# A change to a kernel

A Trainium2 kernel in raw Bass. Each change is traced through the code before it is run; then its result is given, and at the end why.

## The inputs

From the reference program:

~~~python
kernel_name = 'mk_conv_attn_hybrid_d2_conv_nhwc512_r4_e9dcb6'
~~~

The reference program's inputs, by name, type and shape:

~~~text
x: float32 [8, 48, 48, 128]
L0_conv_W_in: float32 [128, 512]
L0_conv_conv_k: float32 [3, 3, 1, 256]
L0_conv_W_xproj: float32 [256, 40]
L0_conv_W_dt: float32 [8, 256]
L0_conv_b_dt: float32 [256]
L0_conv_A_log: float32 [16]
L0_conv_Dskip: float32 [256]
L0_conv_W_dtN: float32 [256, 16]
L0_conv_b_dtN: float32 [16]
L0_conv_ln_g: float32 [256]
L0_conv_ln_b: float32 [256]
L0_conv_W_out: float32 [256, 128]
L0_conv_b_out: float32 [128]
L1_attn_norm_gamma: float32 [128]
L1_attn_w_qkv: float32 [384, 128]
L1_attn_w_out: float32 [128, 128]
L1_attn_out_gamma: float32 [128]
L1_ffn_Wg: float32 [128, 8]
L1_ffn_W1: float32 [8, 128, 384]
L1_ffn_W2: float32 [8, 384, 128]
L1_ffn_W3: float32 [8, 128, 384]
L1_ffn_b3: float32 [8, 384]
~~~

## The kernel

This version passes the check below. Parts that the changes do not touch are left out, as marked.

~~~python
from contextlib import ExitStack
import numpy as np
import concourse.bass as bass
from concourse import mybir
ALU = mybir.AluOpType
ACT = mybir.ActivationFunctionType
AX = mybir.AxisListType
F32 = mybir.dt.float32
BF16 = mybir.dt.bfloat16
U32 = mybir.dt.uint32
I32 = mybir.dt.int32
P = 128
B, H, W, D = 8, 48, 48, 128
L = H * W
DI, NS, RK = 256, 16, 8
HV = DI // P
T = 384
ROWS = T // W
NC = L // T
TT = T // P
NT = L // P
JB = P // NS
NB = DI // JB
QD = 4
# ... lines 25 to 36 stand in the diff
NSC = TOP * NT
TILE0, TILE_STEP, GATHER0 = NSC + 9, 3, 179
GB_ROWS = 6
UIN = 4
WS = 3
LOAD_LEAD = 8
LAG = 3
HS = 8
def constants():
    eye = np.eye(P, dtype=np.float32)
    idx = np.arange(P)
# ... lines 48 to 55 stand in the diff
    running = np.broadcast_to(np.tile((np.arange(NT) > 0).astype(np.float32), NE), (P, NE * NT))
# ... lines 57 to 63 stand in the diff
        def sb(name, shape, dt=F32):
            return ctx.enter_context(nc.sbuf_tensor(name, shape, dt))
        def psum(name):
            return ctx.enter_context(nc.psum_tensor(name, [P, 512], F32))
        eye, group, heads, mean = (sb(n, [P, P]) for n in ("eye", "group", "heads", "mean"))
# ... lines 69 to 75 stand in the diff
        w_b, w_c, w_n = (sb(n, [P, HV, P]) for n in ("w_b", "w_c", "w_n"))
        w_dtn = sb("w_dtn", [P, HV, NS])
        w_dt = sb("w_dt", [RK, DI])
        w_out = sb("w_out", [P, HV, D])
# ... lines 80 to 83 left out
        out_gamma = sb("out_gamma", [P, D])
        w_gate = sb("w_gate", [P, NE])
        w_exp = sb("w_exp", [P, WS, 3 * F + MF])
        b_dt, d_skip, ln_g, ln_b = (vecs[:, 2 * k:2 * k + 2] for k in range(4))
        b_dtn, decay_rate, eps_ln, norm_gamma = (vecs[:, k:k + 1] for k in (8, 9, 10, 11))
# ... lines 89 to 95 left out
        xc = sb("xc", [P, 3, HV, T])
        z_tmp = sb("z_tmp", [P, HV, T])
        sz = sb("sz", [P, 2, HV, T])
# ... lines 99 to 110 stand in the diff
        carry = sb("carry", [P, NB])
        prod = sb("prod", [P, HS, T])
        y = sb("y", [P, HV, T])
        y_sq = sb("y_sq", [P, HV, T])
# ... lines 115 to 128 left out
        owner = big_k[:, NE * NT * 7:NE * NT * 7 + NU * NE].rearrange("p (u e) -> p u e", e=NE)
        tile_expert, expert_of = sb("tile_expert", [P, NU]), sb("expert_of", [P, NU], I32)
        pos, row_of = sb("pos", [P, TOP, NT]), sb("row_of", [P, NSC], I32)
# ... lines 132 to 140 stand in the diff
        class Sem:
            def __init__(self, name, per, unit=1, first=0):
                self.sem = ctx.enter_context(nc.semaphore(name))
                self.per, self.unit, self.first = per, unit, first
            def at(self, i, k):
# ... lines 146 to 178 stand in the diff
            b, k = aux_of[name]
            return aux_free[b].sem, aux_free[b].at(i, k)
        def full(i, name):
            b, k = aux_of[name]
            return aux_full[b].sem, aux_full[b].at(i, k + 1)
        def read(i, name):
            b, k = aux_of[name]
            return aux_free[b].sem, aux_free[b].at(i, k + 1)
        def fills(name):
            return aux_full[aux_of[name][0]].sem
        def frees(name):
            return aux_free[aux_of[name][0]].sem
# ... lines 191 to 197 left out
        SC = NB * NC
        s_const = Sem("s_const", 0)
        s_half = Sem("s_half", 0)
        s_clear, s_setup, s_rate = Sem("s_clear", 0), Sem("s_setup", 0), Sem("s_rate", 0)
        s_x, s_xlast = Sem("s_x", 1, 16 * (NC - 1)), Sem("s_xlast", 1, 16)
        s_norm = Sem("s_norm", 1)
# ... lines 204 to 216 stand in the diff
        s_y = Sem("s_y", 2 * NC)
        s_ysq = Sem("s_ysq", NC)
# ... lines 219 to 234 left out
        s_added = Sem("s_added", TOP, first=1)
# ... lines 236 to 246 left out
        s_out = Sem("s_out", 1, 16, first=16)
# ... lines 248 to 252 left out
        u_in, u_t, u_out = tiles[:, 0:UIN], tiles[:, UIN:UIN + 3], tiles[:, UIN + 3:2 * UIN + 3]
# ... lines 254 to 259 stand in the diff
        PAIR = -4
        assert TILE0 + TILE_STEP * (NPAIR - 1) + PAIR + 2 < GATHER0 <= SC
        block = ctx.enter_context(nc.Block())
        n_const = 0
        N_INIT = 16 * -(-NU // NT)
        @block.sync
        def _(sp):
            nonlocal n_const
            loads = [
# ... lines 269 to 276 stand in the diff
                (w_dtn[:, :, :], a["w_dtn"].rearrange("(h p) n -> p h n", p=P)),
# ... lines 278 to 280 left out
                (w_qkv[:, :], a["w_qkv"]), (w_proj[:, :], a["w_proj"]), (out_gamma[:, :], a["out_gamma"].broadcast_to([P, D])),
                (w_gate[:, :], a["w_gate"]),
            ]
# ... lines 284 to 296 stand in the diff
                if u == 1:
                    sp.wait_ge(s_added.sem, s_added.at(j, 0))
                if u >= UIN:
                    sp.wait_ge(*full(j, f"pair{u - UIN}"))
                sp.dma_start(u_in[:, u % UIN, :], rows_in[P * u:P * u + P, :]).then_inc(s_uload[u % UIN].sem, 16)
            def store_tile(j, u):
                sp.wait_ge(*read(j, f"pair{u + LAG}"))
                sp.dma_start(rows_out[P * u:P * u + P, :], u_out[:, u % UIN, :]).then_inc(s_ostore[u % UIN].sem, 16)
# ... lines 305 to 312 stand in the diff
                                load_tile(j, u)
                        if tile_at(k, TILE_STEP * LAG + PAIR + 2) is not None:
                            store_tile(j, tile_at(k, TILE_STEP * LAG + PAIR + 2))
            sp.wait_ge(s_clear.sem, N_CLEAR)
            zeros = rows_in.rearrange("(k p) d -> p k d", p=P)
            for k in range(0, NU, NT):
                n = min(NT, NU - k)
                sp.dma_start(zeros[:, k:k + n, :], big_u[:, 0:n, :]).then_inc(s_init.sem, 16)
            sp.wait_ge(s_init.sem, N_INIT)
# ... lines 322 to 326 left out
        def _(pool):
# ... lines 328 to 331 left out
            pool.wait_ge(s_clear.sem, N_CLEAR)
# ... lines 333 to 370 left out
        def _(pe):
# ... lines 372 to 374 left out
            def transposes(i, names, src):
                for g, name in enumerate(names):
                    pe.wait_ge(*free(i, name))
# ... lines 378 to 385 left out
            def group_norm(i):
                for k, name in enumerate(("gm", "gv")):
                    pe.wait_ge(*free(i, name))
                    pe.wait_ge(s_gn.sem, s_gn.at(i, k + 1))
                    pe.matmul(aux(name)[:, 0:1], group[:, :], gmv[:, 2 * k:2 * k + 1], start=True, stop=True).then_inc(fills(name), 1)
            def halves(i, name, lhs, rhs, rows=P, inputs=()):
                pe.wait_ge(*free(i, name))
                for x in other_bank(name, *inputs):
                    pe.wait_ge(*read(i, x))
# ... lines 395 to 397 left out
            def conv(i, c, hf, tap):
                use = f"conv{hf}{c}"
                if tap == 0:
                    pe.wait_ge(*free(i, use))
                dy, dx = tap // 3, tap % 3
                ins = pe.matmul(aux(use)[:, 0:T], w_conv[:, tap, P * hf:P * hf + P],
# ... lines 404 to 410 stand in the diff
                if name[:2] == "dt" and name[-1] in "01":
                    for x in other_bank(use, f"dtr{c}"):
                        pe.wait_ge(*read(i, x))
                    ins = pe.matmul(aux(use)[:, 0:T], w_dt[:, P * hf:P * hf + P], dt_r[:, :], start=True, stop=True)
                elif name[0] == "z":
# ... lines 416 to 425 stand in the diff
                ins.then_inc(fills(use), 1)
            def fold_quad(i, c, m):
# ... lines 428 to 430 left out
                pe.wait_ge(s_prod.sem, s_prod.at(i, NB * c + QD * (m + 1)))
# ... lines 432 to 435 left out
            def beside(i, c, n):
# ... lines 437 to 441 left out
                for name, at, dc in BESIDE:
                    if at == n and 0 <= c + dc < NC and dc != 2:
                        if dc == 1:
                            project(i, c + 1, name)
# ... lines 446 to 466 stand in the diff
            def finish(i, c, name):
                use = f"{name}{c}"
                pe.wait_ge(*free(i, use))
                if name == "mean":
# ... lines 471 to 475 left out
                if name != "out":
                    src = y if name == "mean" else y_sq
# ... lines 478 to 485 left out
                ins.then_inc(fills(use), 1)
            def attend_project(i):
                names = [f"xnT{g}" for g in range(NC)]
                for g, name in enumerate(names):
                    pe.wait_ge(s_xn.sem, s_xn.at(i, g + 1))
                    pe.wait_ge(*free(i, name))
# ... lines 492 to 500 left out
                for g in range(NT // 2):
# ... lines 502 to 505 left out
                    for k in range(2):
                        lhs = big_t[:, P * (2 * g + k):P * (2 * g + k + 1)]
# ... lines 508 to 588 left out
            def first(i, lo, hi):
# ... lines 590 to 630 left out
            for k in range(SC):
# ... lines 632 to 638 stand in the diff
            act.wait_ge(s_setup.sem, N_SETUP)
            act.wait_ge(s_half.sem, 1)
            act.wait_ge(s_init.sem, N_INIT)
            act.activation(y_rs[:, 0:1], decay_rate, ACT.Exp).then_inc(s_rate.sem, 1)
            act.wait_ge(s_rate.sem, 1)
            act.activation(decay_rate, y_rs[:, 0:1], ACT.Copy, scale=-1.0).then_inc(s_rate.sem, 1)
# ... lines 645 to 658 left out
            def evacuate(i, name, dst, src, func=ACT.Copy, **kw):
                act.wait_ge(*full(i, name))
                act.activation(dst, src, func, **kw).then_inc(frees(name), 1)
            roots = [0]
            def root(j, buf):
# ... lines 664 to 666 left out
                act.activation(buf, buf, ACT.Exp, scale=-0.5).then_inc(s_root.sem, 1)
# ... lines 668 to 672 left out
            def load_last(i, before):
                act.wait_ge(*read(before, f"out{NC - 1}"))
                load(i, [NC - 1])
            def store(j):
                act.wait_ge(s_added.sem, s_added.at(j, TOP))
                act.dma_start(a["out"][bass.ds(j, 1)].rearrange("o (k p) d -> p (o k) d", p=P), acc).then_inc(s_out.sem, 16)
# ... lines 679 to 682 left out
            def group_norm(i):
                group_var = gmv[:, 5:6]
                act.wait_ge(*read(i, "gv"))
                link(i, act.activation(group_var, group_var, ACT.Ln))
                act.activation(group_var, group_var, ACT.Exp, scale=-0.5).then_inc(s_groot.sem, 1)
# ... lines 688 to 693 stand in the diff
                    act.wait_ge(s_prod.sem, s_prod.at(i, NB * (c - 1)))
# ... lines 695 to 707 stand in the diff
                    act.wait_ge(*read(i, f"dt1{c}"))
                    link(i, act.activation(dt_tmp[:, :, :], dt[:, :, :], ACT.Abs))
                elif k == 1:
                    link(i, act.activation(dt_tmp[:, :, :], dt_tmp[:, :, :], ACT.Exp, scale=-1.0))
                else:
                    act.activation(dt_tmp[:, :, :], dt_tmp[:, :, :], ACT.Ln, bias=1.0).then_inc(s_dtl.sem, 1)
            def tanh_z(i, c, hf):
                if c >= 1 and hf == 0:
# ... lines 716 to 734 stand in the diff
            def inverse_root(i, c, k):
                if k == 0:
                    evacuate(i, f"var{c}", y_rs[:, :], aux(f"var{c}")[:, 0:T], ACT.Ln, bias=eps_ln)
                else:
                    act.wait_ge(*read(i, f"var{c}"))
                    act.activation(y_rs[:, :], y_rs[:, :], ACT.Exp, scale=-0.5).then_inc(s_yrs.sem, 1)
            def affine(i, c):
                act.wait_ge(s_yn.sem, s_yn.at(i, c + 1))
                for hf in range(HV):
                    ins = act.activation(y[:, hf, :], y[:, hf, :], ACT.Identity, bias=ln_b[:, hf:hf + 1], scale=ln_g[:, hf:hf + 1])
# ... lines 745 to 754 stand in the diff
                    softplus(i, c, n - 6)
                if n == 13:
# ... lines 757 to 766 stand in the diff
                    tanh_z(i, c, 0)
# ... lines 768 to 776 left out
            def weights(j, k):
                u = tile_at(k, -3)
# ... lines 779 to 785 stand in the diff
            def experts(j, k):
                u = tile_at(k, 0)
                if u is not None:
                    act.wait_ge(*full(j, f"h{u}"))
                    if u >= 2:
                        act.wait_ge(*read(j, f"g{u - 2}"))
                    act.activation(silu[:, u % 2, :], aux(f"h{u}")[:, 0:F], ACT.Tanh, scale=0.5).then_inc(s_htanh.sem, 1)
                v = tile_at(k, PAIR + 1, NPAIR)
                if v is not None:
# ... lines 795 to 797 left out
                    act.wait_ge(*full(j, name))
                    if v < NU:
                        ins = act.activation(u_t[:, v % 3, :], aux(name)[:, 0:P], ACT.Copy)
                    if u >= 0:
                        ins = act.activation(u_out[:, u % UIN, :], aux(name)[:, P:2 * P], ACT.Copy)
                    ins.then_inc(frees(name), 1)
            def scan(i, c, j, following):
                for n in range(NB):
# ... lines 806 to 813 stand in the diff
                        act.wait_ge(*read(i, f"out{NC - 2}"))
# ... lines 815 to 832 left out
            def attend_project(i):
# ... lines 834 to 837 left out
                act.wait_ge(s_out.sem, s_out.at(i, 0))
                for g in range(NT // 2):
# ... lines 840 to 846 stand in the diff
                act.wait_ge(s_qsub.sem, s_qsub.at(i, 1))
                act.activation(qv[:, 0], qv[:, 0], ACT.Exp).then_inc(s_qexp.sem, 1)
# ... lines 849 to 857 left out
            def route(i):
# ... lines 859 to 862 left out
                act.activation(gw[:, 0, :], gw[:, 0, :], ACT.Exp).then_inc(s_topexp.sem, 1)
# ... lines 864 to 868 left out
            def first(i, lo, hi):
# ... lines 870 to 930 left out
            act.wait_ge(s_out.sem, 16 * (B + 1))
        @block.vector
        def _(dve):
            dve.wait_ge(s_const.sem, n_const)
            for k, (dst, src) in enumerate(((w_b, w_xp[:, :, RK:RK + NS]), (w_c, w_xp[:, :, RK + NS:RK + 2 * NS]), (w_n, w_dtn[:, :, :]))):
                for hf in range(HV):
                    dve.tensor_copy(dst[:, hf, :].rearrange("p (n j) -> p n j", j=JB),
                                    src[:, hf, :].unsqueeze(2).broadcast_to([P, NS, JB])).then_inc(s_setup.sem, 1)
            taps = state[:, 0:6, :].rearrange("p s t -> p (s t)").rearrange("p (k d) -> p k d", d=DI)
# ... lines 940 to 946 stand in the diff
            count = [0, 0]
# ... lines 948 to 955 left out
            def turn(i):
                for g in range(NC):
                    dve.wait_ge(*read(i, f"xT{g}"))
                    ins = dve.bn_stats(gst[:, g, :], gx[:, 1 + ROWS * g:1 + ROWS * g + ROWS, 1:1 + W])
                    link(i, ins)
            def group_norm(i):
                part = gst[:, :, :].rearrange("p g (s k) -> p (g s) k", k=3)
# ... lines 963 to 971 left out
                dve.wait_ge(*full(i, "gm"))
                dve.tensor_copy(gmv[:, 4:5], aux("gm")[:, 0:1]).then_inc(frees("gm"), 1)
                dve.wait_ge(*read(i, "gm"))
                link(i, dve.tensor_tensor(gmv[:, 3:4], gmv[:, 0:1], gmv[:, 4:5], ALU.subtract))
                dve.scalar_tensor_tensor(out=gmv[:, 2:3], in0=gmv[:, 3:4], scalar=gmv[:, 3:4], in1=gmv[:, 1:2],
                                         op0=ALU.mult, op1=ALU.add).then_inc(s_gn.sem, 1)
                dve.wait_ge(*full(i, "gv"))
                dve.tensor_scalar(gmv[:, 5:6], aux("gv")[:, 0:1], 1e-5, None, ALU.add).then_inc(frees("gv"), 1)
                dve.wait_ge(s_groot.sem, s_groot.at(i, 1))
                link(i, dve.scalar_tensor_tensor(out=gmv[:, 6:7], in0=gmv[:, 4:5], scalar=-1.0, in1=gmv[:, 5:6],
                                                 op0=ALU.mult, op1=ALU.mult))
# ... lines 983 to 1006 stand in the diff
                    dve.wait_ge(s_tanh.sem, s_tanh.at(i, 2 * c + hf + 1))
                    dve.scalar_tensor_tensor(out=sz[:, c % 2, hf, :], in0=z_tmp[:, hf, :], scalar=1.0, in1=aux(use)[:, 0:T],
                                             op0=ALU.add, op1=ALU.mult).then_inc(frees(use), 1)
            def skip(i, c, hf):
                dve.wait_ge(s_fold.sem, s_fold.at(i, NB // QD * c + 4 * (hf + 1)))
                dve.scalar_tensor_tensor(out=y[:, hf, :], in0=xc[:, c % 3, hf, :], scalar=d_skip[:, hf:hf + 1], in1=ps_y[:, 0:T],
                                         op0=ALU.mult, op1=ALU.add).then_inc(s_y.sem, 1)
            def finish(i, c, n):
# ... lines 1015 to 1017 left out
                if n == 8:
                    use = f"mean{c}"
                    dve.wait_ge(*full(i, use))
                    dve.wait_ge(s_y.sem, s_y.at(i, 2 * c + 2))
                    dve.tensor_tensor(y[:, :, :], y[:, :, :], both(aux(use)[:, 0:T]), ALU.subtract).then_inc(frees(use), 1)
                if n == 15:
                    dve.wait_ge(s_yrs.sem, s_yrs.at(i, c + 1))
                    dve.wait_ge(*read(i, f"mean{c}"))
# ... lines 1026 to 1029 left out
                if n == 22:
                    use = f"out{c}"
                    dve.wait_ge(*full(i, use))
                    tok = slice(TT * c, TT * c + TT)
                    dve.tensor_tensor(t1[:, tok, :].rearrange("p k d -> p (k d)"), aux(use)[:, 0:T],
# ... lines 1035 to 1047 stand in the diff
                    if j is not None:
                        experts(j, k)
# ... lines 1050 to 1063 stand in the diff
                        s0 = n % HS - QD + 1
                        link(i, dve.tensor_copy(carry[:, n - QD + 1:n + 1], state[:, s0:s0 + QD, T - 1]))
# ... lines 1066 to 1072 left out
            def stats(i, k, src, twice=False):
# ... lines 1074 to 1083 left out
                dve.tensor_scalar(r1[:, :], mv[:, :, 1], 1e-5, None, ALU.add).then_inc(s_var.sem, 1)
                roots[0] += 1
                dve.wait_ge(s_root.sem, s_root.at(i, roots[0]))
                if twice:
                    tie(i, dve.tensor_tensor(r2[:, :], mv[:, :, 1], r1[:, :], ALU.mult))
                    tie(i, dve.tensor_tensor(r2[:, :], r2[:, :], r1[:, :], ALU.mult))
                    dve.tensor_scalar(r2[:, :], r2[:, :], 1e-5, None, ALU.add).then_inc(s_var.sem, 1)
# ... lines 1091 to 1095 left out
            def normalise(i, k, src, dst):
                dve.wait_ge(s_coef.sem, s_coef.at(i, k + 1))
                for g in range(NC):
                    for t in range(TT * g, TT * g + TT):
                        ins = dve.tensor_scalar(dst[:, t, :], src[:, t, :], r1[:, t:t + 1], nb[:, t:t + 1], ALU.mult, ALU.add)
                    ins.then_inc(s_xn.sem, 1)
            def attend_start(i):
                dve.wait_ge(*read(i, f"out{NC - 1}"))
                stats(i, 0, t1, twice=True)
# ... lines 1105 to 1115 stand in the diff
                dve.wait_ge(s_kexp.sem, s_kexp.at(i, 1))
                tie(i, dve.reciprocal(k_col[:, 3:4], k_col[:, 1:2]))
                dve.wait_ge(s_qexp.sem, s_qexp.at(i, 1))
                tie(i, dve.tensor_reduce(q_sum[:, :], q, AX.X, ALU.add))
                tie(i, dve.reciprocal(q_max[:, :], q_sum[:, :]))
                dve.tensor_tensor(q, q, q_max[:, :].unsqueeze(2).broadcast_to([P, NT * NH, DH]), ALU.mult).then_inc(s_q.sem, 1)
                dve.wait_ge(*full(i, "ctx"))
                dve.tensor_tensor(ctx_t[:, :], aux("ctx")[:, 0:D], heads[:, :], ALU.mult).then_inc(frees("ctx"), 1)
# ... lines 1124 to 1130 stand in the diff
                normalise(i, 1, ao, ao)
                dve.wait_ge(s_xn.sem, s_xn.at(i, 2 * NC))
                tie(i, dve.tensor_tensor(ao, ao, out_gamma[:, :].unsqueeze(1).broadcast_to([P, NT, D]), ALU.mult))
                tie(i, dve.tensor_tensor(acc, t1[:, :, :], ao, ALU.add))
            def route(i):
                stats(i, 2, acc)
                normalise(i, 2, acc, big_u)
                dve.wait_ge(*full(i, "logit"))
# ... lines 1139 to 1141 left out
                ins.then_inc(frees("logit"), 1)
                dve.wait_ge(*read(i, "logit"))
                dve.tensor_tensor(gw[:, 0, :], top[:, :, 1], top[:, :, 0], ALU.subtract).then_inc(s_top.sem, 1)
# ... lines 1145 to 1211 left out
            def first(i, lo, hi):
# ... lines 1213 to 1246 left out
            route(j)
            sort(j)
# ... lines 1249 to 1255 stand in the diff
    from concourse import mybir as _mybir
    from concourse.bass_utils import run_bass_kernel_spmd as _run
    v = {k: _np.asarray(x) for k, x in v.items()}
    s, t, f = "L0_conv_", "L1_attn_", "L1_ffn_"
    halves = lambda x: x.reshape(HV, P).T
# ... lines 1261 to 1283 left out
~~~

## The check

Each version is built for the chip and then run in the instruction-level simulator with its race detector on. The run must end, and the outputs must be finite and agree with the reference within bounds. A version can fail by a data race, a semaphore race, a deadlock, NaN or inf, wrong values, a read of memory that it has not written, or a refusal by the build. The simulator fills memory that was never written with NaN and refuses most reads of bytes that still belong to an earlier tile.

## Change 1, to the kernel above

~~~diff
--- before.py
+++ after.py
@@ -25,12 +25,13 @@
 NH, DH = 8, 16
 NE, F = 8, 384
 MF = F // P
-PARTS = 3
-N_CLEAR, N_SETUP = 4, 17
+N_CLEAR, N_SETUP = 4, 16
 ACT_STEPS, DVE_STEPS = (13, 4), (63, 58)
+GROUPS = NC * NB // QD
+XS = 3
 BESIDE = (("dtr", 0, 1), ("dt0", 2, 1), ("dt1", 4, 1), ("C", 6, 1), ("mean", 8, -1), ("B", 10, 1), ("var", 12, -1),
           ("conv0", 13, 2), ("dtN", 17, 1), ("out", 21, -1), ("conv1", 23, 2), ("z0", 26, 1), ("z1", 28, 1))
-CONV_AT = ((13, 13, 13, 14, 14, 15, 15, 16, 16), (23, 23, 23, 24, 24, 24, 25, 25, 25))
+CONV_AT = ((13, 13, 13, 14, 14, 14, 15, 15, 15), (23, 23, 23, 24, 24, 24, 25, 25, 25))
 FOLD_LAG = 3
 TOP = 2
 NU = (TOP * L + NE * (P - 1)) // P
@@ -48,8 +49,6 @@
     group = (idx[:, None] // 4 == idx[None, :] // 4).astype(np.float32) / 4
     heads = (idx[:, None] // DH == idx[None, :] // DH).astype(np.float32)
     mean = np.full((P, P), 1.0 / DI, np.float32)
-    r = np.arange(32 * PARTS) % 32
-    copy = np.stack([(r[:, None] == JB * b + idx[None, :] % JB) for b in range(4)], 1)
     fold = np.stack([(JB * b + idx[:, None] % JB == np.arange(32)[None, :]) for b in range(4)], 1)
     iota = np.broadcast_to(np.arange(NU, dtype=np.float32), (P, NU))
     before = (idx[:, None] < idx[None, :]).astype(np.float32)
@@ -57,7 +56,7 @@
     return {
         "eye": eye, "group": group, "heads": heads, "mean": mean, "iota": np.ascontiguousarray(iota), "before": before,
         "full": np.ones((P, P), np.float32), "running": np.ascontiguousarray(running),
-        "copy": np.ascontiguousarray(copy.astype(np.float32)), "fold": np.ascontiguousarray(fold.astype(np.float32)),
+        "fold": np.ascontiguousarray(fold.astype(np.float32)),
     }
 def build(nc, a):
     with ExitStack() as ctx:
@@ -69,7 +68,6 @@
         before, full_ones = sb("before", [P, P]), sb("full_ones", [P, P])
         iota, running = sb("iota", [P, NU]), sb("running", [P, NE, NT])
         fold = sb("fold", [P, 4, 32])
-        copy = sb("copy", [32 * PARTS, 4, P], BF16)
         w_conv = sb("w_conv", [P, 9, DI])
         w_z = sb("w_z", [P, DI])
         w_xp = sb("w_xp", [P, HV, RK + 2 * NS])
@@ -99,12 +97,9 @@
         dt = sb("dt", [P, HV, T])
         dt_tmp = sb("dt_tmp", [P, HV, T])
         dt_r = sb("dt_r", [RK, T])
-        parts = sb("parts", [P, PARTS, HV, T], BF16)
-        rest = sb("rest", [P, HV, T])
-        x_stack = sb("x_stack", [32 * PARTS, 2, HV * QD, T], BF16)
-        dt_stack = sb("dt_stack", [32 * PARTS, 2, HV * QD, T], BF16)
+        x_rep = sb("x_rep", [P, XS, QD, T])
+        dt_rep = sb("dt_rep", [P, XS, QD, T])
         b_rep = sb("b_rep", [P, T])
-        db_rep = sb("db_rep", [P, 2, T])
         c_rep = sb("c_rep", [P, 2, T])
         inflow = sb("inflow", [P, 2, T])
         state = sb("state", [P, HS, T])
@@ -132,9 +127,9 @@
         where = sb("where", [P, NT, NE], U32)
         place = sb("place", [P, NT, NE])
         gw = sb("gw", [P, 4, NT])
-        ps_dt = [psum(n) for n in ("ps_dt0", "ps_dt1")]
-        ps_x, ps_y = psum("ps_x"), psum("ps_y")
-        ps_main, ps_h, ps_g, ps_sum = (psum(n) for n in ("ps_main", "ps_h", "ps_g", "ps_sum"))
+        ps_decay = [psum(n) for n in ("ps_decay0", "ps_decay1")]
+        ps_db = [psum(n) for n in ("ps_db0", "ps_db1")]
+        ps_y, ps_main, ps_h, ps_g = (psum(n) for n in ("ps_y", "ps_main", "ps_h", "ps_g"))
         class Next:
             def __init__(self, j, ahead=1):
                 self.j, self.ahead = j, ahead
@@ -146,33 +141,34 @@
                 if isinstance(i, Next):
                     return i.j * (self.per * self.unit) + (self.first + (i.ahead * self.per + k) * self.unit)
                 return i * (self.per * self.unit) + (self.first + k * self.unit)
-        banks = [ps_main, ps_h, ps_g, ps_sum]
-        MAIN, HB, GB, SB = range(4)
+        banks = [ps_main, ps_h, ps_g]
+        MAIN, HB, GB = range(3)
         scan_uses = [f"xT{g}" for g in range(NC)] + ["gm", "gv"]
         scan_uses += [f"conv{hf}0" for hf in range(HV)]
-        scan_uses += [f"{name}0" for name, n, dc in BESIDE if dc == 1 and n < 15]
+        scan_uses += [f"{name}0" for name, n, dc in BESIDE if name != "dtN" and dc == 1 and n < 15]
         scan_uses += [f"conv{hf}1" for hf in range(HV)]
-        scan_uses += [f"{name}0" for name, n, dc in BESIDE if dc == 1 and n >= 15]
+        scan_uses += [f"{name}0" for name, n, dc in BESIDE if name != "dtN" and dc == 1 and n >= 15]
         for c in range(NC):
-            scan_uses += [f"{name}{c + dc}" for name, n, dc in BESIDE if 0 <= c + dc < NC]
+            scan_uses += [f"{name}{c + dc}" for name, n, dc in BESIDE if name != "dtN" and 0 <= c + dc < NC]
         scan_uses += [f"{name}{NC - 1}" for name, n, dc in BESIDE if dc == -1]
         attn_uses = [f"xnT{g}" for g in range(NC)] + [f"kT{g}" for g in range(NC)] + [f"qv{g}" for g in range(NT // 2)]
         attn_uses += [f"ek{g}" for g in range(NC)] + ["ctx", "ctx2"] + [f"qT{g}" for g in range(NC)]
         attn_uses += [f"ao{g}" for g in range(NC)] + [f"uT{g}" for g in range(NC)] + ["logit", "rank"]
         placed = [(name, MAIN) for name in scan_uses]
-        placed += [(name, (HB, GB, SB)[n % 3]) for n, name in enumerate(attn_uses)]
+        placed += [(name, (HB, GB)[n % 2]) for n, name in enumerate(attn_uses)]
         NPAIR = NU + LAG
-        placed += [(f"pair{v}", SB) for v in range(NPAIR)]
+        placed += [("pair0", GB), ("pair1", GB)]
         for u in range(NU):
-            placed += [(f"h{u}", HB), (f"g{u}", GB)]
+            placed += [(f"h{u}", HB), (f"g{u}", GB), (f"pair{u + 2}", GB)]
+        placed += [(f"pair{NU + 2}", GB)]
         aux_of = {}
-        aux_per = [0] * 4
+        aux_per = [0] * 3
         for name, b in placed:
             aux_of[name] = (b, aux_per[b])
             aux_per[b] += 1
-        bank_names = ("main", "h", "g", "sum")
-        aux_full = [Sem(f"{bank_names[b]}_full", aux_per[b]) for b in range(4)]
-        aux_free = [Sem(f"{bank_names[b]}_free", aux_per[b], first=1) for b in range(4)]
+        bank_names = ("main", "h", "g")
+        aux_full = [Sem(f"{bank_names[b]}_full", aux_per[b]) for b in range(3)]
+        aux_free = [Sem(f"{bank_names[b]}_free", aux_per[b], first=1) for b in range(3)]
         def aux(name):
             return banks[aux_of[name][0]]
         def free(i, name):
@@ -204,13 +200,13 @@
         s_tanh = Sem("s_tanh", 2 * NC)
         s_dtl = Sem("s_dtl", NC)
         s_dt = Sem("s_dt", NC)
-        s_hi, s_rest, s_mid, s_lo = (Sem(n, 2 * NC) for n in ("s_hi", "s_rest", "s_mid", "s_lo"))
-        s_xstack = Sem("s_xstack", NC, 16 * PARTS * QD)
-        s_dtstack = Sem("s_dtstack", NC, 16 * PARTS * QD)
-        s_dtrep = Sem("s_dtrep", SC)
+        s_xdram = Sem("s_xdram", NC, 16 * QD)
+        s_dtdram = Sem("s_dtdram", NC, 16 * QD)
+        s_rep = [Sem(f"s_rep{b}", GROUPS // XS, 32) for b in range(XS)]
         s_decay = Sem("s_decay", SC)
-        s_xrep = Sem("s_xrep", SC)
-        s_xread = Sem("s_xread", SC, first=1)
+        s_inflow = Sem("s_inflow", SC)
+        s_dtn = Sem("s_dtn", NC)
+        s_db = Sem("s_db", NC)
         s_state = Sem("s_state", SC)
         s_prod = Sem("s_prod", SC)
         s_fold = Sem("s_fold", SC // QD)
@@ -254,6 +250,8 @@
         gathered = (big_u[:, :, :], big_k[:, :].rearrange("p (k d) -> p k d", d=D))
         rows_in = nc.dram_tensor("rows_in", [NU * P, D], F32, kind="Internal").ap()
         rows_out = nc.dram_tensor("rows_out", [NU * P, D], F32, kind="Internal").ap()
+        x_dram = nc.dram_tensor("x_dram", [3, HV, 32, QD * T], F32, kind="Internal").ap()
+        dt_dram = nc.dram_tensor("dt_dram", [2, HV, 32, QD * T], F32, kind="Internal").ap()
         def tile_at(k, shift, n=NU):
             u, r = divmod(k - TILE0 - shift, TILE_STEP)
             return u if r == 0 and 0 <= u < n else None
@@ -269,8 +267,6 @@
                 (eye[:, :], a["eye"]), (group[:, :], a["group"]), (heads[:, :], a["heads"]), (mean[:, :], a["mean"]),
                 (iota[:, :], a["iota"]), (before[:, :], a["before"]), (full_ones[:, :], a["full"]),
                 (running[:, :, :], a["running"].rearrange("p (e t) -> p e t", e=NE)), (fold[:, :, :], a["fold"]),
-                (prod[0:32 * PARTS, 0:2, 0:256].rearrange("p s t -> p s t"),
-                 a["copy"].rearrange("p (s b) m -> p s (b m)", s=2)),
                 (y[:, 0, 0:DI], a["w_in"][:, 0:DI]), (w_z[:, :], a["w_in"][:, DI:2 * DI]),
                 (state[:, 0:6, :].rearrange("p s t -> p (s t)"), a["conv_k"].broadcast_to([P, 9 * DI])),
                 (w_xp[:, :, :], a["w_xp"].rearrange("(h p) n -> p h n", p=P)),
@@ -284,13 +280,29 @@
             for dst, src in loads:
                 sp.dma_start(dst, src).then_inc(s_const.sem, 16)
             n_const = 16 * len(loads)
-            def stack(i, c, k):
-                s_full, dst_of = ((s_xstack, x_stack), (s_dtstack, dt_stack))[k]
-                sp.wait_ge(s_lo.sem, s_lo.at(i, 2 * c + k + 1))
-                for part in range(PARTS):
-                    for q in range(QD):
-                        dst = dst_of[32 * part:32 * part + 32, c % 2].rearrange("p (h q) t -> p h q t", q=QD)[:, :, q, :]
-                        sp.dma_start(dst, parts[32 * q:32 * q + 32, part]).then_inc(s_full.sem, 16)
+            def rows_of(dram, q):
+                return dram[:, :, T * q:T * q + T].rearrange("h r t -> r h t")
+            def spread_x(i, c):
+                sp.wait_ge(*read(i, f"conv1{c}"))
+                for q in range(QD):
+                    sp.dma_start(rows_of(x_dram[c % 3], q), xc[32 * q:32 * q + 32, c % 3]).then_inc(s_xdram.sem, 16)
+            def spread_dt(i, c):
+                sp.wait_ge(s_dt.sem, s_dt.at(i, c + 1))
+                for q in range(QD):
+                    if q == 1:
+                        sp.wait_ge(s_xdram.sem, s_xdram.at(i, c + 1))
+                    sp.dma_start(rows_of(dt_dram[c % 2], q), dt[32 * q:32 * q + 32, :, :]).then_inc(s_dtdram.sem, 16)
+            def repeat(i, j, g):
+                c, m = divmod(g, NB // QD)
+                h, b = divmod(m, QD)
+                slot = g % XS
+                copies = lambda dram: dram[h, JB * b:JB * b + JB, :].unsqueeze(0).broadcast_to([NS, JB, QD * T])
+                if j is not None or g >= XS:
+                    sp.wait_ge(s_state.sem, s_state.at(i, QD * (g - XS + 1)))
+                sp.dma_start(x_rep[:, slot].rearrange("p q t -> p (q t)"), copies(x_dram[c % 3])).then_inc(s_rep[slot].sem, 16)
+                if m == 0:
+                    sp.wait_ge(s_dtdram.sem, s_dtdram.at(i, c + 1))
+                sp.dma_start(dt_rep[:, slot].rearrange("p q t -> p (q t)"), copies(dt_dram[c % 2])).then_inc(s_rep[slot].sem, 16)
             def load_tile(j, u):
                 if u == 0:
                     sp.wait_ge(s_scatter.sem, s_scatter.at(j, NSC))
@@ -305,8 +317,16 @@
             def image(i, j):
                 for k in range(-NB, SC):
                     c, n = k // NB + 1, k % NB
-                    if i is not None and c < NC and n in (7, 20):
-                        stack(i, c, 0 if n == 7 else 1)
+                    if i is not None:
+                        if k < 0 and n in (0, 15):
+                            spread_x(i, 0 if n == 0 else 1)
+                        if 0 <= k and c + 1 < NC and n == 26:
+                            spread_x(i, c + 1)
+                        if c < NC and n == 15:
+                            spread_dt(i, c)
+                        g = (k + 2 * QD) // QD
+                        if k % QD == 0 and 0 <= g < GROUPS:
+                            repeat(i, j, g)
                     if j is not None:
                         for u in range(NU):
                             if k == max(TILE0 + TILE_STEP * u + PAIR - LOAD_LEAD, NSC):
@@ -404,7 +424,17 @@
                                 gx[:, ROWS * c + dy:ROWS * c + dy + ROWS, dx:dx + W], start=tap == 0, stop=tap == 8)
                 if tap == 8:
                     ins.then_inc(fills(use), 1)
+            def drift(i, c):
+                pe.wait_ge(s_dt.sem, s_dt.at(i, c + 1))
+                if not isinstance(i, int) or c >= 2:
+                    pe.wait_ge(s_inflow.sem, s_inflow.at(i, NB * (c - 1)))
+                for h in range(HV):
+                    ins = pe.matmul(ps_db[c % 2][:, 0:T], w_n[:, h, :], dt[:, h, :], start=h == 0, stop=h == HV - 1)
+                ins.then_inc(s_dtn.sem, 1)
             def project(i, c, name):
+                if name == "dtN":
+                    drift(i, c)
+                    return
                 use = f"{name}{c}"
                 hf = int(name[-1]) if name[-1] in "01" else 0
                 pe.wait_ge(*free(i, use))
@@ -416,10 +446,8 @@
                     ins = pe.matmul(aux(use)[:, 0:T], w_z[:, P * hf:P * hf + P],
                                     gx[:, ROWS * c + 1:ROWS * c + 1 + ROWS, 1:1 + W], start=True, stop=True)
                 else:
-                    if name == "dtN":
-                        pe.wait_ge(s_dt.sem, s_dt.at(i, c + 1))
-                    lhs = {"B": w_b, "C": w_c, "dtr": w_xp[:, :, 0:RK], "dtN": w_n}[name]
-                    rhs = dt if name == "dtN" else xc[:, c % 3]
+                    lhs = {"B": w_b, "C": w_c, "dtr": w_xp[:, :, 0:RK]}[name]
+                    rhs = xc[:, c % 3]
                     rows = RK if name == "dtr" else P
                     for h in range(HV):
                         ins = pe.matmul(aux(use)[0:rows, 0:T], lhs[:, h, :], rhs[:, h, :], start=h == 0, stop=h == HV - 1)
@@ -446,21 +474,10 @@
                         else:
                             finish(i, c - 1, name)
             def scan(i, c, j):
-                par = c % 2
-                pe.wait_ge(s_dtstack.sem, s_dtstack.at(i, c + 1))
-                pe.wait_ge(s_xstack.sem, s_xstack.at(i, c + 1))
                 for n in range(NB):
                     k = NB * c + n
-                    hf, b, q = n // 16, n % 16 // 4, n % 4
-                    pe.wait_ge(s_xread.sem, s_xread.at(i, k))
-                    pe.matmul(ps_x[:, 0:T], copy[:, b, :], x_stack[:, par, QD * hf + q, :],
-                              start=True, stop=True).then_inc(s_xrep.sem, 1)
                     if j is not None:
                         experts(j, k)
-                    if j is not None or k >= 2:
-                        pe.wait_ge(s_state.sem, s_state.at(i, k - 1))
-                    pe.matmul(ps_dt[n % 2][:, 0:T], copy[:, b, :], dt_stack[:, par, QD * hf + q, :],
-                              start=True, stop=True).then_inc(s_dtrep.sem, 1)
                     if n % QD == FOLD_LAG and k >= QD:
                         fold_quad(i, (k - QD) // NB, (n // QD - 1) % (NB // QD))
                     beside(i, c, n)
@@ -632,7 +649,7 @@
                 experts(j, k)
         @block.scalar
         def _(act):
-            for s in (s_added, *aux_free, s_xread, s_out):
+            for s in (s_added, *aux_free, s_out):
                 act.sem_inc(s.sem, s.first)
             act.wait_ge(s_const.sem, n_const)
             act.wait_ge(s_clear.sem, N_CLEAR)
@@ -688,6 +705,7 @@
             def copy_conv(i, c, hf):
                 if c >= 3:
                     act.wait_ge(s_y.sem, s_y.at(i, 2 * (c - 3) + 2))
+                    act.wait_ge(s_xdram.sem, s_xdram.at(i, c - 2))
                 evacuate(i, f"conv{hf}{c}", xc[:, c % 3, hf, :], aux(f"conv{hf}{c}")[:, 0:T])
             def copy_C(i, c):
                 if c >= 2:
@@ -695,13 +713,14 @@
                 evacuate(i, f"C{c}", c_rep[:, c % 2, :], aux(f"C{c}")[:, 0:T])
             def copy_B(i, c):
                 if c >= 1:
-                    act.wait_ge(*read(i, f"dtN{c - 1}"))
+                    act.wait_ge(s_db.sem, s_db.at(i, c))
                 evacuate(i, f"B{c}", b_rep[:, :], aux(f"B{c}")[:, 0:T])
             def copy_dtr(i, c):
                 evacuate(i, f"dtr{c}", dt_r[:, :], aux(f"dtr{c}")[0:RK, 0:T])
             def add_bias(i, c, hf):
                 if c >= 1 and hf == 0:
-                    act.wait_ge(s_rest.sem, s_rest.at(i, 2 * c))
+                    act.wait_ge(s_dtdram.sem, s_dtdram.at(i, c))
+                    act.wait_ge(s_dtn.sem, s_dtn.at(i, c))
                 evacuate(i, f"dt{hf}{c}", dt[:, hf, :], aux(f"dt{hf}{c}")[:, 0:T], ACT.Identity, bias=b_dt[:, hf:hf + 1])
             def softplus(i, c, k):
                 if k == 0:
@@ -716,19 +735,6 @@
                     act.wait_ge(*read(i, f"z1{c - 1}"))
                 act.wait_ge(*full(i, f"z{hf}{c}"))
                 act.activation(z_tmp[:, hf, :], aux(f"z{hf}{c}")[:, 0:T], ACT.Tanh, scale=0.5).then_inc(s_tanh.sem, 1)
-            def first_part(i, c, k):
-                if k:
-                    act.wait_ge(s_dt.sem, s_dt.at(i, c + 1))
-                    act.wait_ge(s_xstack.sem, s_xstack.at(i, c + 1))
-                else:
-                    act.wait_ge(*read(i, f"conv1{c}"))
-                    if c:
-                        act.wait_ge(s_dtstack.sem, s_dtstack.at(i, c))
-                src = dt if k else xc[:, c % 3]
-                act.activation(parts[:, 0], src[:, :, :], ACT.Copy).then_inc(s_hi.sem, 1)
-            def second_part(i, c, k):
-                act.wait_ge(s_rest.sem, s_rest.at(i, 2 * c + k + 1))
-                act.activation(parts[:, 1], rest[:, :, :], ACT.Copy).then_inc(s_mid.sem, 1)
             def square(i, c):
                 act.wait_ge(*read(i, f"mean{c}"))
                 act.activation(y_sq[:, :, :], y[:, :, :], ACT.Square).then_inc(s_ysq.sem, 1)
@@ -745,10 +751,7 @@
                 ins.then_inc(s_yaff.sem, 1)
             def project(i, c, n):
                 if n == 1:
-                    first_part(i, c, 0)
                     copy_dtr(i, c)
-                if n == 4:
-                    second_part(i, c, 0)
                 if n in (3, 5):
                     add_bias(i, c, (n - 3) // 2)
                 if n in (6, 7):
@@ -757,10 +760,6 @@
                     softplus(i, c, 2)
                 if n == 11:
                     copy_B(i, c)
-                if n == 15:
-                    first_part(i, c, 1)
-                if n == 18:
-                    second_part(i, c, 1)
                 if n == 7:
                     copy_C(i, c)
                 if n == 27:
@@ -779,7 +778,7 @@
                 if u is not None:
                     e = act.value_load(expert_of[0:1, u:u + 1], min_val=0, max_val=NE - 1)
                     if u < WS:
-                        act.wait_ge(aux_free[SB].sem, aux_free[SB].at(j, 0))
+                        act.wait_ge(*free(j, "pair0"))
                     else:
                         act.wait_ge(*full(j, f"pair{u - WS + LAG}"))
                     act.dma_start(w_exp[:, u % WS, :], a["w_exp"][bass.ds(e, 1)].rearrange("o p f -> p (o f)")).then_inc(s_w[u % WS].sem, 16)
@@ -806,8 +805,12 @@
                     k = NB * c + n
                     if j is not None and k == 0:
                         sort(j)
-                    act.wait_ge(s_dtrep.sem, s_dtrep.at(i, k + 1))
-                    act.activation(ps_dt[n % 2][:, 0:T], ps_dt[n % 2][:, 0:T], ACT.Exp, scale=decay_rate).then_inc(s_decay.sem, 1)
+                    g, q = divmod(k, QD)
+                    if q == 0:
+                        act.wait_ge(s_rep[g % XS].sem, s_rep[g % XS].at(i, g // XS + 1))
+                    if j is not None or k >= 2:
+                        act.wait_ge(s_state.sem, s_state.at(i, k - 1))
+                    act.activation(ps_decay[n % 2][:, 0:T], dt_rep[:, g % XS, q, :], ACT.Exp, scale=decay_rate).then_inc(s_decay.sem, 1)
                     if j is not None:
                         weights(j, k)
                     if c == NC - 1 and n == 24 and following is not None:
@@ -840,7 +843,7 @@
                     evacuate(i, f"qv{g}", qv[:, :, 2 * g:2 * g + 2, :].rearrange("p w k d -> p k w d"),
                              aux(f"qv{g}")[:, :].rearrange("p (k w d) -> p k w d", k=2, w=2))
             def attend_context(i):
-                for g in (NC - 3, NC - 2, NC - 1):
+                for g in (NC - 2, NC - 1):
                     act.wait_ge(*read(i, f"kT{g}"))
                 act.wait_ge(s_kmax.sem, s_kmax.at(i, 1))
                 act.activation(big_k[:, :], big_k[:, :], ACT.Exp, bias=k_col[:, 0:1], accum_out=k_col[:, 1:2]).then_inc(s_kexp.sem, 1)
@@ -940,7 +943,6 @@
             for tap in range(9):
                 dve.tensor_tensor(w_conv[:, tap, :], y[:, 0, 0:DI], taps[:, tap, :], ALU.mult).then_inc(s_setup.sem, 1)
             dve.tensor_scalar(w_qkv[:, :], w_qkv[:, :], norm_gamma, None, ALU.mult).then_inc(s_setup.sem, 1)
-            dve.tensor_copy(copy[:, :, :].rearrange("p (s b) m -> p s (b m)", s=2), prod[0:32 * PARTS, 0:2, 0:256]).then_inc(s_setup.sem, 1)
             dve.wait_ge(s_clear.sem, N_CLEAR)
             dve.wait_ge(s_setup.sem, N_SETUP)
             dve.tensor_scalar(vecs[:, 4:8], vecs[:, 4:8], 0.5, None, ALU.mult).then_inc(s_half.sem, 1)
@@ -983,24 +985,15 @@
                 inner = gx[:, 1:1 + H, 1:1 + W]
                 dve.tensor_scalar(inner, inner, gmv[:, 5:6], gmv[:, 6:7], ALU.mult, ALU.add).then_inc(s_norm.sem, 1)
             def project(i, c, n):
-                if n in (2, 16):
-                    k = 0 if n == 2 else 1
-                    src = dt if k else xc[:, c % 3]
-                    dve.wait_ge(s_hi.sem, s_hi.at(i, 2 * c + k + 1))
-                    dve.tensor_tensor(rest[:, :, :], src[:, :, :], parts[:, 0], ALU.subtract).then_inc(s_rest.sem, 1)
-                if n in (6, 19):
-                    k = 0 if n == 6 else 1
-                    dve.wait_ge(s_mid.sem, s_mid.at(i, 2 * c + k + 1))
-                    dve.tensor_tensor(parts[:, 2], rest[:, :, :], parts[:, 1], ALU.subtract).then_inc(s_lo.sem, 1)
                 if n == 14:
                     dve.wait_ge(s_dtl.sem, s_dtl.at(i, c + 1))
                     dve.scalar_tensor_tensor(out=dt[:, :, :], in0=dt[:, :, :], scalar=0.0, in1=dt_tmp[:, :, :],
                                              op0=ALU.max, op1=ALU.add).then_inc(s_dt.sem, 1)
                 if n == 18:
-                    use = f"dtN{c}"
-                    dve.wait_ge(*full(i, use))
-                    dve.scalar_tensor_tensor(out=db_rep[:, c % 2, :], in0=aux(use)[:, 0:T], scalar=b_dtn, in1=b_rep[:, :],
-                                             op0=ALU.add, op1=ALU.mult).then_inc(frees(use), 1)
+                    dve.wait_ge(s_dtn.sem, s_dtn.at(i, c + 1))
+                    dve.wait_ge(*read(i, f"B{c}"))
+                    dve.scalar_tensor_tensor(out=ps_db[c % 2][:, 0:T], in0=ps_db[c % 2][:, 0:T], scalar=b_dtn, in1=b_rep[:, :],
+                                             op0=ALU.add, op1=ALU.mult).then_inc(s_db.sem, 1)
                 if n in (27, 30):
                     hf = 0 if n == 27 else 1
                     use = f"z{hf}{c}"
@@ -1035,13 +1028,15 @@
                                       x_tok[:, tok, :].rearrange("p k d -> p (k d)"), ALU.add).then_inc(frees(use), 1)
             def inflows(i, c, n):
                 k = NB * c + n
-                dve.wait_ge(s_xrep.sem, s_xrep.at(i, k + 1))
+                g, q = divmod(k, QD)
+                if q == 0:
+                    dve.wait_ge(s_rep[g % XS].sem, s_rep[g % XS].at(i, g // XS + 1))
                 if k >= 2:
                     dve.wait_ge(s_state.sem, s_state.at(i, k - 1))
-                dve.tensor_tensor(inflow[:, n % 2, :], ps_x[:, 0:T], db_rep[:, c % 2, :], ALU.mult).then_inc(s_xread.sem, 1)
+                dve.tensor_tensor(inflow[:, n % 2, :], x_rep[:, g % XS, q, :], ps_db[c % 2][:, 0:T], ALU.mult).then_inc(s_inflow.sem, 1)
             def scan(i, c, j):
                 if c == 0:
-                    dve.wait_ge(*read(i, f"dtN{c}"))
+                    dve.wait_ge(s_db.sem, s_db.at(i, c + 1))
                     inflows(i, c, 0)
                 for n in range(NB):
                     k = NB * c + n
@@ -1050,14 +1045,14 @@
                     if n + 1 < NB:
                         inflows(i, c, n + 1)
                     elif c + 1 < NC:
-                        dve.wait_ge(*read(i, f"dtN{c + 1}"))
+                        dve.wait_ge(s_db.sem, s_db.at(i, c + 2))
                         inflows(i, c + 1, 0)
-                    dve.wait_ge(s_xread.sem, s_xread.at(i, k + 1))
+                    dve.wait_ge(s_inflow.sem, s_inflow.at(i, k + 1))
                     dve.wait_ge(s_decay.sem, s_decay.at(i, k + 1))
                     if k >= HS:
                         dve.wait_ge(s_prod.sem, s_prod.at(i, k - HS + 1))
                     init = carry[:, n:n + 1] if c else 0.0
-                    dve.tensor_tensor_scan(state[:, n % HS, :], ps_dt[n % 2][:, 0:T], inflow[:, n % 2, :], init,
+                    dve.tensor_tensor_scan(state[:, n % HS, :], ps_decay[n % 2][:, 0:T], inflow[:, n % 2, :], init,
                                            ALU.mult, ALU.add).then_inc(s_state.sem, 1)
                     if n % QD == QD - 1:
                         dve.wait_ge(s_state.sem, s_state.at(i, k + 1))
@@ -1105,11 +1100,11 @@
                 normalise(i, 0, t1, big_u)
             def attend_context(i):
                 q = qv[:, 0].rearrange("p k (h d) -> p (k h) d", d=DH)
-                for g in (NC - 3, NC - 2, NC - 1):
+                for g in (NC - 2, NC - 1):
                     dve.wait_ge(*read(i, f"kT{g}"))
                 tie(i, dve.tensor_reduce(k_col[:, 2:3], big_k[:, :], AX.X, ALU.max))
                 dve.tensor_scalar(k_col[:, 0:1], k_col[:, 2:3], -1.0, None, ALU.mult).then_inc(s_kmax.sem, 1)
-                for g in (NT // 2 - 3, NT // 2 - 2, NT // 2 - 1):
+                for g in (NT // 2 - 2, NT // 2 - 1):
                     dve.wait_ge(*read(i, f"qv{g}"))
                 tie(i, dve.tensor_reduce(q_max[:, :], q, AX.X, ALU.max))
                 dve.tensor_tensor(q, q, q_max[:, :].unsqueeze(2).broadcast_to([P, NT * NH, DH]), ALU.subtract).then_inc(s_qsub.sem, 1)
@@ -1124,7 +1119,7 @@
                 dve.wait_ge(*full(i, "ctx2"))
                 dve.tensor_scalar(ctx_o[:, :], aux("ctx2")[:, 0:D], k_col[:, 3:4], DH ** -0.5, ALU.mult, ALU.mult).then_inc(frees("ctx2"), 1)
             def attend_norm(i):
-                for g in (NC - 3, NC - 2, NC - 1):
+                for g in (NC - 2, NC - 1):
                     dve.wait_ge(*read(i, f"ao{g}"))
                 ao = big_k[:, :].rearrange("p (k d) -> p k d", d=D)
                 stats(i, 1, ao)
@@ -1249,7 +1244,7 @@
             for k in range(GATHER0 + NSC + GB_ROWS + 1):
                 experts(j, k)
 _ORDER = ["x", "w_in", "conv_k", "w_xp", "w_dt", "w_dtn", "w_out", "b_out", "vecs", "norm_gamma", "w_qkv", "w_proj",
-          "out_gamma", "w_gate", "w_exp", "before", "full", "running", "eye", "group", "heads", "mean", "iota", "copy", "fold"]
+          "out_gamma", "w_gate", "w_exp", "before", "full", "running", "eye", "group", "heads", "mean", "iota", "fold"]
 def kernel(**v):
     import numpy as _np
     import concourse.bacc as _bacc
~~~

### Trace

1. The hunks, in order.
- Constants: `copy` and `PARTS` go, `N_SETUP` becomes 16, `GROUPS` and `XS` appear, and `CONV_AT` shifts.
- SBUF: `parts`, `rest`, `x_stack`, `dt_stack`, `db_rep` and `copy` go; `x_rep` and `dt_rep` come.
- PSUM: `ps_dt`, `ps_x` and `ps_sum` give way to `ps_decay` and `ps_db`; the aux banks fall from four to three and `dtN` leaves MAIN.
- Semaphores: `s_xdram`, `s_dtdram`, `s_rep`, `s_inflow`, `s_dtn` and `s_db` are new.
- DRAM: `x_dram` and `dt_dram`, with `spread_x`, `spread_dt` and `repeat` on SP.
- PE: `drift` is new and the copy matmuls are removed.
- ACT: decay comes from `dt_rep`; the `first_part` and `second_part` steps go.
- DVE: inflow is `x_rep` times `ps_db`; the waits on the last uses shrink from three to two.

2. Constants: L = 2304, NC = 6, NB = 32, SC = 192, GROUPS = 48, and `GROUPS // XS` = 16. Setup increments are 6 copies, 9 taps and 1 for `w_qkv`, so 16 matches `N_SETUP`. `copy` also leaves the constants dictionary and `_ORDER`.

3. SBUF per partition: removed are 4608 + 3072 + 12288 + 12288 + 3072 + 1024 = 36352 bytes; added are 2·3·4·384·4 = 36864. Growth is 512 bytes, and the full total cannot be formed. PSUM is 2 + 2 + 4 = 8 banks, which just fits.

4. Does the layout survive? Step n has h = n//16, b = n%16//4, q = n%4. `rows_of` puts channel 128h + 32q + r at row r, column block q. `copies` takes rows 8b to 8b+7 sixteen times, so partition 8s+j gets channel 128h+32q+8b+j, as the removed copy matrix did. The source is [16, 8, 1536] against a destination of [128, 1536]: equal element counts and the same order. Nothing printed shows the builder refusing it.

5. Slot reuse in `repeat`: g = 3 waits for `s_state` at 4·(3−3+1) = 4, so steps 0 to 3 are finished. The scan of each step waited for `s_inflow` and `s_decay`, so both readers of slot 0 are done. With `j` set and g = 0 the value is 8 below the previous image's end, covering group 45, the former holder of slot 0. Group 47 waits for 4·45. Each `s_rep[slot]` gets two DMAs of 16, consumers wait for the full 32·(g//3+1), and the next pair on that slot follows consumption. This semaphore is clean.

6. PSUM hazards. ACT writes `ps_decay[n % 2]` only after state k−1 in count, meaning step k−2 has been scanned. `drift` waits for `s_inflow` at 32(c−1), the end of chunk c−2, before rewriting `ps_db[c % 2]`; for a next image with c = 0 that reaches the end of chunk 4, which held bank 0. DVE multiplies one PSUM input by one SBUF input. The Trainium skill's PSUM page allows one PSUM tensor input and 4-byte writes, so these operands are legal.

7. Bank order: `pair0`, `pair1`, then g0, pair2, through pair45, gives 46 pairs, equal to NPAIR. The PE lines issuing h and g are left out; the printed pair offset of −4 puts pair u+2 at two steps after `h{u}`, which is compatible. `b_rep` reuse is held by `s_db`, and `dt` reuse by both `s_dtdram` and `s_dtn`.

8. Is `s_dtdram` safe? `spread_dt(c)` is issued at n = 15 and adds 64. At n = 24 `repeat` with m = 0 waits for `s_dtdram.at(i, c + 1)` = 64(c+1) on the same SP. The next `spread_dt` is 32 steps later, after that wait, so only one chunk's increments can be outstanding. It closes.

9. Is `s_xdram` equally safe? It also counts 64 per chunk, from four DMAs of 16. In the lead, k = −32 has n = 0 and calls `spread_x(i, 0)`, then no wait on its completion follows. At k = −17, n = 15, the code order is `spread_x(i, 0 if n == 0 else 1)`, thus `spread_x(i, 1)`, and then `spread_dt(i, 0)`. Inside the latter, at q = 1: `sp.wait_ge(s_xdram.sem, s_xdram.at(i, c + 1))`, with c = 0 a wait for 64. By then eight DMAs, worth 128, have been issued on this semaphore.

10. Could something order chunk 0's completion before chunk 1's issue? `spread_x(i, 1)` waits for `read(i, "conv11")`, which is an ACT evacuation. `copy_conv` waits for `s_xdram` only when c ≥ 3, so conv11's evacuation into `xc` slot 1 waits on no chunk 0 transfer. The dt chain, through `s_dt.at(i, 1)`, is PE, ACT and DVE work on `xc` in SBUF; it never consumes `x_dram`. Nothing closes this.

11. Does one queue make completions FIFO? The Trainium skill's DMA page says completion is not FIFO per issuing engine, and that with two DMAs in flight on one semaphore a threshold can pass on the later one's early increments. So 64 can be met by, say, 48 from chunk 0 and 16 from chunk 1. That wait is the only one before `repeat` g = 0 at k = −8 that speaks of `x_dram[0]`. Its first DMA has no `s_xdram` wait of its own; the subsequent `s_dtdram` wait concerns other transfers. The read of `x_dram[0]` could therefore also meet an unfinished write.

12. Steady state: `spread_dt(i, 1)` at k = 15 waits for 128, when only chunks 0 and 1 were issued, so it is exact. `spread_x(i, 2)` comes at k = 26, after it, and `spread_dt(i, 2)` waits for 192. Only the lead of each image has two chunks outstanding. `x_dram` slot reuse is covered by the `s_state` waits, which by k = 24 of scan chunk c have passed chunk c−1.

13. Hang check: at k = 12 group 5 has been issued, feeding steps through 23, while SP waits at k = 15 for dt finished by DVE at n = 14. At k = 26 SP waits for conv12, and groups through step 35 have been issued. No cycle appears.

14. Forecast: banks, slots, shapes and counts hold. The lead wait of 64 on `s_xdram` stands with 128 in flight, and different increments can meet it. That wait precedes the exposed DRAM read, so a semaphore race ranks first, with a data race on `x_dram` as its consequence.

Verdict before the run: it fails with a semaphore race (chance of passing: 17 in 100).

### Result

The version failed with a semaphore race.

~~~text
SemaphoreRace: SP (I-93) waits for semaphore $117 s_xdram >= 64, which can be met by SP (I-81) (incremented it to 16), SP (I-82) (incremented it to 32), SP (I-83) (incremented it to 48), SP (I-84) (incremented it to 64) and also by SP (I-86) (incremented it to 80), SP (I-87) (incremented it to 96), SP (I-88) (incremented it to 112), SP (I-89) (incremented it to 128): on hardware the wait may pass after either.
~~~

## Trying a fix

Step 9 found this fault. I-93 is the wait for 64 at `q == 1` in `spread_dt(i, 0)`; I-81 to I-84 are chunk 0's four transfers and I-86 to I-89 chunk 1's. A repair must order chunk 1's increments after chunk 0's; waiting before chunk 1's issue does so.

~~~diff
--- before.py
+++ after.py
@@ -285,4 +285,6 @@
             def spread_x(i, c):
                 sp.wait_ge(*read(i, f"conv1{c}"))
+                if c:
+                    sp.wait_ge(s_xdram.sem, s_xdram.at(i, c))
                 for q in range(QD):
                     sp.dma_start(rows_of(x_dram[c % 3], q), xc[32 * q:32 * q + 32, c % 3]).then_inc(s_xdram.sem, 16)
~~~

Chunk 1's transfers now start only after 64, when chunk 0's alone can be in flight, so its increments follow those counted. The later wait for 64 in `spread_dt` and the one in `copy_conv` at c = 3 are covered too. From c = 2 the new wait repeats one already passed. It depends only on earlier SP transfers, so no cycle arises, and no count or space changes. The remaining risk is a fault in the many other hunks that this stop hid. Chance of passing: 76 in 100.

The patched version passed the check.

The run confirms that waiting for chunk 0's full count before `spread_x(i, 1)` issues removes the reported race; no chip ran it. The patch cures the fault, giving up the overlap of the first two chunks' transfers into `x_dram`. From c = 2 the added wait is redundant. Separate semaphores for even and odd chunks would also serve, so it was too strong to say that a repair must order chunk 1's increments after chunk 0's. No hunk of change 1 was tested alone.

## Why change 1 failed

The deciding rule is in the Trainium skill's DMA page: with two DMAs in flight on one semaphore, a threshold can pass before the first has landed.

Before the change, ACT kept the batches apart: `first_part` waited for `s_xstack` before `dt` was split, and for `s_dtstack` before the next chunk's `xc` was split.

By that page's rule a chip could be harmed: SP could pass early and replicate unfinished `x_dram[0]` rows. This is not run.

The trace in hindsight. The forecast was right. Steps 9 and 10 decided it, and step 11 supplied the DMA rule. Step 7 rested partly on left-out PE lines. The exposed read of `x_dram[0]` in step 11 is closed in the patched version, where chunk 0 has landed in full before chunk 1 is issued. That version's pass also bears out, for the simulator, the bank order, the `repeat` layout and the absence of a hang in steps 4, 7 and 13.

To carry over. When a change puts several DMA batches on one cumulative semaphore, check for each wait that every increment it does not count is ordered after the wait or after the increments it counts, including in the lead-in trips where the issue order differs from the steady loop.
